# A change to a kernel

A Trainium2 kernel in Tile for eight cores. Each change is traced through the code before it is run; then its result is given, and at the end why.

## The inputs

From the reference program:

~~~python
kernel_name = 'mk_conv_preact_d1_conv_nchw64_r2_faa51e'
_drawn_inputs = setup_float32
def setup_float32(seed: int=0):
    np.random.seed(seed)
    _w = jnp.asarray
    def _rec_inputs():
        import jax
        import jax.numpy as jnp
        _gk = jax.random.key(0)
        x = 7.22e-05 + 1 * jax.random.normal(jax.random.fold_in(_gk, 1), (32, 32, 32, 32), jnp.float32)
        return x
    x = _rec_inputs()
    def _L0_conv_setup():
        import jax, jax.numpy as jnp
        import numpy as np
        PS = 8
        E = 8
        def patchify(x, ps):
            B, C, h, w = x.shape
            nv, nh = (h // ps, w // ps)
            xp = jnp.pad(x, ((0, 0), (0, 0), (1, 1), (1, 1)))
            k = ps + 2
            iv = jnp.arange(nv)[:, None] * ps + jnp.arange(k)[None, :]
            ih = jnp.arange(nh)[:, None] * ps + jnp.arange(k)[None, :]
            win = xp[:, :, iv[:, None, :, None], ih[None, :, None, :]]
            return win.reshape(B * nv * nh, C, k, k)
        def unpatchify(y, h, w, ps):
            y = y[:, :, 1:-1, 1:-1]
            nv, nh = (h // ps, w // ps)
            C = y.shape[1]
            p = y.reshape(-1, C, nv * nh, ps * ps)
            B = p.shape[0]
            p = p.transpose(0, 1, 3, 2)
            p = p.reshape(B, C, ps, ps, nv, nh)
            p = p.transpose(0, 1, 4, 2, 5, 3)
            return p.reshape(B, C, h, w)
        key = jax.random.key(0)
        k1, k2, k3 = jax.random.split(key, 3)
        C = 32
        x = jax.random.normal(k1, (32, C, 32, 32), dtype=jnp.float32)
        Wg = jax.random.normal(k2, (C, E), dtype=jnp.float32) * 0.05
        bg = jnp.zeros((E,), dtype=jnp.float32)
        Wexp = jax.random.normal(k3, (E, C, C, 3, 3), dtype=jnp.float32) * 0.05
        bexp = jnp.zeros((E, C), dtype=jnp.float32)
        return {'x': x, 'Wg': Wg, 'bg': bg, 'Wexp': Wexp, 'bexp': bexp}
    _L0_conv_all = _L0_conv_setup()
    _L0_conv_in = {k: v for k, v in _L0_conv_all.items() if k in ('Wg', 'bg', 'Wexp', 'bexp')}
    del _L0_conv_all
    return {'x': x, 'L0_conv_Wg': _L0_conv_in['Wg'], 'L0_conv_bg': _L0_conv_in['bg'], 'L0_conv_Wexp': _L0_conv_in['Wexp'], 'L0_conv_bexp': _L0_conv_in['bexp']}
def setup_float32(seed=0):
    import zlib
    import numpy as np
    out = dict(_drawn_inputs(seed))
    spreads = {'L0_conv_bg': (0.0, 0.1), 'L0_conv_bexp': (0.0, 0.8)}
    factors = {}
    for name, (base, spread) in spreads.items():
        noise = np.random.default_rng([zlib.crc32(name.encode()), seed]).standard_normal(out[name].shape)
        drawn = base * np.exp(spread * noise) if base else spread * noise
        out[name] = jnp.asarray(drawn.astype(out[name].dtype))
    for name, factor in factors.items():
        out[name] = (out[name] * factor).astype(out[name].dtype)
    return out
def setup_inputs():
    return {k: jnp.asarray(v).astype(jnp.bfloat16) for k, v in setup_float32(0).items()}
~~~

## The kernel

This version passes the check below.

~~~python
import numpy as np
import ml_dtypes
import concourse.tile as tile
import concourse.bass as bass
from concourse import mybir
from concourse.libnrt import (
    PhysicalAddress,
    get_dma_mask_from_physical,
    logical_to_physical_core_id,
)
BF = mybir.dt.bfloat16
F32 = mybir.dt.float32
A = mybir.AluOpType
AF = mybir.ActivationFunctionType
AX = mybir.AxisListType
def input_shard_spec():
    return {"x": (("core_a", "core_b", "hbm"), None, None, None)}
def _consts():
    eye = np.eye(128, dtype=np.float32)
    c8 = np.zeros((128, 8), np.float32)
    ind = np.zeros((128, 8, 5, 5), np.float32)
    seln = np.zeros((128, 2, 100), np.float32)
    dmask = np.zeros((128, 2, 25), np.float32)
    cnt = np.zeros((128, 5, 5), np.float32)
    for p in range(128):
        c8[p, p % 8] = 1.0
        for k in range(8):
            h, w = (128 * k + p) // 32, (128 * k + p) % 32
            for nv in range(5):
                for nh in range(5):
                    if 8 * nv - 1 <= h <= 8 * nv + 8 and 8 * nh - 1 <= w <= 8 * nh + 8:
                        ind[p, k, nv, nh] = 1.0
        b, c0 = p // 32, p % 32
        for n0 in range(25):
            m = 25 * c0 + n0
            dn = m // 32 - (25 * c0) // 32
            dmask[p, dn, n0] = 0.01
            seln[p, dn, 4 * (m // 32) + b] = 1.0
    cnt[:] = ind.sum(axis=(0, 1))[None]
    tie = np.tile(np.arange(8, 0, -1, dtype=np.float32), (128, 1))
    perm = np.zeros((128, 128), np.float32)
    for k in range(2):
        for b in range(4):
            for c in range(16):
                perm[32 * b + 16 * k + c, 64 * k + 16 * b + c] = 1.0
    cb = np.concatenate([eye, c8, ind.reshape(128, 200), perm], axis=1)
    cf = np.concatenate(
        [seln.reshape(128, 200), cnt.reshape(128, 25), dmask.reshape(128, 50), tie], axis=1
    )
    return cb.astype(ml_dtypes.bfloat16), cf.astype(np.float32)
def kernel(tc, ins, outs):
    nc = tc.nc
    x, wexp, bexp = ins["x"], ins["L0_conv_Wexp"], ins["L0_conv_bexp"]
    wg, bg = ins["L0_conv_Wg"], ins["L0_conv_bg"]
    out = outs[0]
    cb_np, cf_np = _consts()
    cbd = nc.inline_tensor(cb_np, name="cbd")
    cfd = nc.inline_tensor(cf_np, name="cfd")
    V, S, G, T = nc.vector, nc.scalar, nc.gpsimd, nc.tensor
    D = nc.dram_tensor("win_scratch", [800, 400], BF)
    D2 = nc.dram_tensor("wg_scratch", [3200, 8], BF)
    E = mybir.EngineType
    with (
        tc.sbuf_pool(name="sb", bufs=1) as sb,
        tc.psum_pool(name="pc", bufs=8) as pc,
        tc.manual_schedule(engines={E.PE, E.Activation, E.DVE, E.Pool, E.SP}),
    ):
        def bank():
            return pc.tile([128, 512], F32, name="ps")
        xt = sb.tile([128, 1024], BF, name="xt")
        cb = sb.tile([128, 464], BF, name="cb")
        cf = sb.tile([128, 283], F32, name="cf")
        wt = sb.tile([128, 576], BF, name="wt")
        wgs = sb.tile([128, 25, 8], BF, name="wgs")
        bgr = sb.tile([100, 8], BF, name="bgr")
        bm = sb.tile([64, 32], BF, name="bm")
        xw = sb.tile([128, 5, 5, 10, 10], BF, name="xw")
        wv = wexp.rearrange("e co ci kh kw -> (e co ci kh kw)").rearrange(
            "(ec r f) -> r ec f", r=2, f=576
        )
        eps = sb.tile([128, 1], F32, name="eps")
        V.memset(eps[:], 1e-5)
        for k in range(2):
            nc.sync.dma_start(
                out=xt[:, 512 * k:512 * k + 512],
                in_=x.rearrange("b c h w -> (b c) (h w)")[:, 512 * k:512 * k + 512],
            )
        nc.scalar.dma_start(
            out=D2[:, :].rearrange("(n c) e -> n (c e)", n=100),
            in_=wg[:, :].rearrange("c e -> (c e)").unsqueeze(0).to_broadcast([100, 256]),
        )
        nc.scalar.dma_start(out=cb[:], in_=cbd[:, :])
        nc.sync.dma_start(out=cf[:], in_=cfd[:, :])
        G.memset(bm[:], 0.0)
        G.memset(xw[:].rearrange("p v h r c -> p (v h r c)"), 0.0)
        nc.sync.dma_start(out=wgs[:], in_=D2[:, :].rearrange("(p n) e -> p n e", n=25))
        for r in range(2):
            nc.sync.dma_start(out=wt[64 * r:64 * r + 64, :], in_=wv[r])
        nc.sync.dma_start(out=bgr[:], in_=bg[:].unsqueeze(0).to_broadcast([100, 8]))
        nc.sync.dma_start(out=bm[0:64:8, :], in_=bexp[:, :])
        eye = cb[:, 0:128]
        c8 = cb[:, 128:136]
        ind = cb[:, 136:336].rearrange("p (k n) -> p k n", k=8)
        perm = cb[:, 336:464]
        seln = cf[:, 0:200].rearrange("p (d n) -> p d n", d=2)
        cnt = cf[:, 200:225]
        dmask = cf[:, 225:275].rearrange("p (d n) -> p d n", d=2)
        tie = cf[0:100, 275:283]
        warm = sb.tile([128, 2], F32, name="warm")
        S.activation(warm[:, 0:1], eps[:], AF.Sqrt)
        xT = sb.tile([128, 8, 128], BF, name="xT")
        st = sb.tile([128, 2, 6], F32, name="st")
        mv = sb.tile([128, 2], F32, name="mv")
        sd = sb.tile([128, 1], F32, name="sd")
        rs = sb.tile([128, 1], F32, name="rs")
        nmr = sb.tile([128, 1], F32, name="nmr")
        q = sb.tile([128, 25], F32, name="q")
        xps = []
        for k2 in range(2):
            ps = bank()
            xps.append(ps)
            for k in range(4):
                kk = 4 * k2 + k
                T.matmul(
                    ps[:, 128 * k:128 * k + 128], xt[:, 128 * kk:128 * kk + 128], eye,
                    start=(k == 0), stop=(k == 3), skip_group_check=True,
                )
        for k in range(2):
            V.bn_stats(out=st[:, k, :], in_=xt[:, 512 * k:512 * k + 512])
        V.bn_aggr(out=mv[:], in_=st[:])
        def xt_evac(k2):
            S.activation(
                xT[:, 4 * k2:4 * k2 + 4, :],
                xps[k2][:].rearrange("p (k m) -> p k m", k=4),
                AF.Copy,
            )
        xt_evac(0)
        S.activation(sd[:], mv[:, 1:2], AF.Sqrt, bias=eps[:])
        xt_evac(1)
        V.tensor_scalar(out=q[:], in0=cnt, scalar1=mv[:, 0:1], scalar2=None, op0=A.mult)
        V.reciprocal(rs[:], sd[:])
        V.tensor_scalar(
            out=nmr[:], in0=mv[:, 0:1], scalar1=rs[:], scalar2=-1.0, op0=A.mult, op1=A.mult
        )
        Fp = bank()
        for k in range(8):
            T.matmul(Fp[:, 0:25], xT[:, k, :], ind[:, k, :], start=(k == 0), stop=(k == 7))
        xv = xt[:].rearrange("p (v r h j) -> p v h r j", v=4, r=8, h=4)
        def norm(eng, o_, i_):
            eng.tensor_scalar(
                out=o_, in0=i_, scalar1=mv[:, 0:1], scalar2=rs[:], op0=A.subtract, op1=A.mult
            )
        G_halo = (xw[:, 0:4, 0:3, 1:9, 9], xv[:, :, 1:4, :, 0])
        norm(G, *G_halo)
        for nv in range(2):
            norm(V, xw[:, nv, 0:4, 1:9, 1:9], xv[:, nv])
        for nv in range(2, 4):
            S.activation(
                xw[:, nv, 0:4, 1:9, 1:9], xv[:, nv], AF.Identity, bias=nmr[:], scale=rs[:]
            )
        norm(V, xw[:, 0:4, 1:5, 1:9, 0], xv[:, :, :, :, 7])
        V.tensor_copy(xw[:, 1:5, :, 0, :], xw[:, 0:4, :, 8, :])
        S.activation(xw[:, 0:3, :, 9, :], xw[:, 1:4, :, 1, :], AF.Copy)
        S.activation(warm[:, 1:2], sd[:], AF.Exp)
        Z = sb.tile([96, 25, 4, 10, 10], BF, name="Z")
        Dw = D[:, :].rearrange("(c n) (b f) -> b c n f", n=25, b=4)
        Dr = D[:, :].rearrange("(n c) f -> c n f", c=32)
        for k, (c0, c1) in enumerate(((0, 17), (17, 32))):
            for b in range(4):
                eng = nc.sync if b % 2 == 0 else nc.gpsimd
                eng.dma_start(
                    out=Dw[b, c0:c1],
                    in_=xw[32 * b + c0:32 * b + c1].rearrange("p v h r c -> p (v h) (r c)"),
                )
        for n0, n1 in ((0, 13), (13, 25)):
            for kh in range(3):
                nc.sync.dma_start(
                    out=Z[32 * kh:32 * kh + 32, n0:n1].rearrange("p n b r c -> p n (b r c)")[
                        :, :, 0:380
                    ],
                    in_=Dr[:, n0:n1, 10 * kh:10 * kh + 380],
                )
        Fc = sb.tile([128, 25], F32, name="Fc")
        V.tensor_tensor(out=Fc[:], in0=Fp[:, 0:25], in1=q[:], op=A.subtract)
        Fm = sb.tile([128, 2, 25], F32, name="Fm")
        V.scalar_tensor_tensor(
            out=Fm[:], in0=Fc[:].unsqueeze(1).to_broadcast([128, 2, 25]), scalar=rs[:],
            in1=dmask, op0=A.mult, op1=A.mult,
        )
        pr1 = sb.tile([128, 2, 8, 25], F32, name="pr1")
        V.tensor_tensor(
            out=pr1[:],
            in0=Fm[:].unsqueeze(2).to_broadcast([128, 2, 8, 25]),
            in1=wgs[:].rearrange("p n e -> p e n").unsqueeze(1).to_broadcast([128, 2, 8, 25]),
            op=A.mult,
        )
        pr2 = sb.tile([128, 2, 8], F32, name="pr2")
        V.tensor_reduce(out=pr2[:], in_=pr1[:], axis=AX.X, op=A.add)
        lgp = bank()
        for d in range(2):
            T.matmul(
                lgp[0:100, 0:8], seln[:, d, :], pr2[:, d, :], start=(d == 0), stop=(d == 1)
            )
        lg = sb.tile([100, 8], F32, name="lg")
        V.tensor_tensor(out=lg[:], in0=lgp[0:100, 0:8], in1=bgr[:], op=A.add)
        mx = sb.tile([100, 1], F32, name="mx")
        V.tensor_reduce(out=mx[:], in_=lg[:], axis=AX.X, op=A.max)
        d_ = sb.tile([100, 8], F32, name="d_")
        V.tensor_scalar(out=d_[:], in0=lg[:], scalar1=mx[:], scalar2=None, op0=A.subtract)
        eq = sb.tile([100, 8], F32, name="eq")
        V.scalar_tensor_tensor(
            out=eq[:], in0=d_[:], scalar=0.0, in1=tie, op0=A.is_ge, op1=A.mult
        )
        m2 = sb.tile([100, 1], F32, name="m2")
        V.tensor_reduce(out=m2[:], in_=eq[:], axis=AX.X, op=A.max)
        ohr = sb.tile([100, 2, 8, 8], BF, name="ohr")
        V.tensor_scalar(
            out=ohr[:],
            in0=eq[:].unsqueeze(1).unsqueeze(3).to_broadcast([100, 2, 8, 8]),
            scalar1=m2[:], scalar2=None, op0=A.is_equal,
        )
        ex = sb.tile([100, 8], F32, name="ex")
        sm = sb.tile([100, 1], F32, name="sm")
        S.activation(ex[:], d_[:], AF.Exp, accum_out=sm[:])
        pr = sb.tile([100, 1], F32, name="pr")
        V.reciprocal(pr[:], sm[:])
        dg = sb.tile([100, 100], BF, name="dg")
        S.activation(dg[:], eye[0:100, 0:100], AF.Copy, scale=pr[:])
        ohp = bank()
        T.matmul(ohp[:, 0:100], ohr[:].rearrange("p r e c -> p (r e c)"), dg[:])
        oh = sb.tile([128, 100], BF, name="oh")
        S.activation(oh[:], ohp[:, 0:100], AF.Copy)
        PR = ((0, 52), (52, 100))
        BD = []
        for k, (p0, p1_) in enumerate(PR):
            t = sb.tile([128, 8, p1_ - p0], BF, name=f"BD{k}")
            BD.append(t)
        def block_diag(k):
            p0, p1_ = PR[k]
            n_ = p1_ - p0
            V.tensor_tensor(
                out=BD[k][:],
                in0=ohp[:, p0:p1_].unsqueeze(1).to_broadcast([128, 8, n_]),
                in1=c8.unsqueeze(2).to_broadcast([128, 8, n_]),
                op=A.mult,
            )
        WS = [
            sb.tile([96, 3, 32, p1_ - p0], BF, name=f"WS{k}") for k, (p0, p1_) in enumerate(PR)
        ]
        Y = sb.tile([128, 2, 832], BF, name="Y")
        YT = sb.tile([128, 2, 2, 400], BF, name="YT")
        recv = sb.tile([128, 2, 2, 8, 256], BF, name="recv")
        alt = [0]
        def select(k, kw):
            np_ = PR[k][1] - PR[k][0]
            for qq in range(2):
                pss = [bank() for _ in range(2)]
                for kh in range(3):
                    for r in range(2):
                        o = qq * 288 + kh * 3 + kw
                        T.matmul(
                            pss[r][32 * kh:32 * kh + 32, 0:8 * np_],
                            wt[64 * r:64 * r + 64, o:o + 280:9],
                            BD[k][64 * r:64 * r + 64, :, :],
                            start=True, stop=True, skip_group_check=True,
                            tile_position=(64 * r, 32 * kh),
                        )
                for r in range(2):
                    src = pss[r][0:96, 0:8 * np_].rearrange("p (c n) -> p c n", c=8)
                    dst = WS[k][:, kw, :, :].rearrange("p (c s) n -> p s c n", s=4)[
                        :, 2 * r + qq
                    ]
                    if alt[0] % 9 in (0, 2, 4, 6, 8):
                        S.activation(dst, src, AF.Copy)
                    else:
                        V.tensor_copy(dst, src)
                    alt[0] += 1
        def slots(k):
            base = 13 * k
            ls = [
                [(base + 4 * g + j, b, j) for j in range(4)] for g in range(3) for b in range(4)
            ]
            if k == 0:
                ls.append([(12, b, b) for b in range(4)])
            return ls
        Bs = sb.tile([128, 25], F32, name="Bs")
        def bias():
            Bp = bank()
            for k in range(2):
                for j in range(4):
                    T.matmul(
                        Bp[32 * j:32 * j + 32, 13 * k:13 * k + 12],
                        bm[:],
                        oh[0:64, 52 * k:52 * k + 48].rearrange(
                            "p (g j b) -> p j g b", g=3, j=4
                        )[:, j],
                        start=True, stop=True, skip_group_check=True,
                    )
            for j in range(4):
                T.matmul(
                    Bp[32 * j:32 * j + 32, 12:13], bm[:], oh[0:64, 48 + j:49 + j],
                    start=True, stop=True, skip_group_check=True,
                )
            V.tensor_copy(Bs[:], Bp[:, 0:25])
        yps = {}
        def conv(k, g):
            sl = slots(k)[4 * g:4 * g + 4]
            if g % 2 == 0:
                yps[k, g // 2] = bank()
            yp = yps[k, g // 2]
            o = 256 * (g % 2)
            w = 64 * len(sl)
            for i, ps_ in enumerate(sl):
                for kw in range(3):
                    for n, b, lane in ps_:
                        T.matmul(
                            yp[32 * lane:32 * lane + 32, o + 64 * i:o + 64 * i + 64],
                            WS[k][:, kw, :, 4 * n + b - PR[k][0]],
                            Z[:, n, b, 0:8, kw:kw + 8],
                            start=(kw == 0), stop=(kw == 2), skip_group_check=True,
                            tile_position=(0, 32 * lane),
                        )
            s0 = 13 * k + 4 * g
            if len(sl) == 1:
                S.activation(
                    Y[:, k, 768:832], yp[:, o:o + 64], AF.Identity, bias=Bs[:, s0:s0 + 1]
                )
                return
            V.tensor_tensor(
                out=Y[:, k, 256 * g:256 * g + w].rearrange("p (g f) -> p g f", f=64),
                in0=yp[:, o:o + w].rearrange("p (g f) -> p g f", f=64),
                in1=Bs[:, s0:s0 + len(sl)].unsqueeze(2).to_broadcast([128, len(sl), 64]),
                op=A.add,
            )
        tps = {}
        def turn(k, g):
            if g == 0:
                tps[k] = [bank(), bank()]
            for b in range(4):
                o, bl = 64 * (b // 2), b % 2
                tp = tps[k][bl]
                if g == 3:
                    l = slice(32 * b, 32 * b + 32)
                    T.matmul(
                        tp[o:o + 64, 384:416], Y[l, 0, 768:832], eye[l, l],
                        start=True, stop=True, skip_group_check=True,
                        tile_position=(32 * b, o),
                    )
                    continue
                T.matmul(
                    tp[o:o + 64, 128 * g:128 * g + 128],
                    Y[:, k, 64 * (4 * g + b):64 * (4 * g + b) + 64],
                    eye,
                    start=True, stop=True, skip_group_check=True,
                )
        def turn_out(k):
            tp = tps[k]
            lo, w = (0, 400) if k == 0 else (16, 384)
            S.activation(YT[:, k, 0, lo:lo + w], tp[0][:, 0:w], AF.Relu)
            V.tensor_scalar(
                out=YT[:, k, 1, lo:lo + w], in0=tp[1][:, 0:w], scalar1=0.0, scalar2=None,
                op0=A.max,
            )
            if k == 0:
                for bl in range(2):
                    S.activation(YT[:, 1, bl, 0:16], tp[bl][:, 400:416], AF.Relu)
        fps = {}
        def resid(k):
            fp = fps[k] = bank()
            for v in range(4):
                for bh in range(2):
                    o = 64 * k + 32 * bh
                    T.matmul(
                        fp[32 * v:32 * v + 32, 256 * bh:256 * bh + 256], perm[:, o:o + 32],
                        xt[:, 256 * v:256 * v + 256],
                        start=(bh == 0), stop=False, skip_group_check=True,
                    )
        def fin(k):
            fp = fps[k]
            for nh in range(4):
                for v in range(4):
                    n = 5 * v + nh
                    T.matmul(
                        fp[32 * v:32 * v + 32, :].rearrange(
                            "p (b i m j) -> p m b i j", b=2, i=8, m=4
                        )[:, nh],
                        YT[:, k, :, :].rearrange("p b m -> p (b m)")[:, n:n + 776:25],
                        eye,
                        start=False, stop=(nh == 3), skip_group_check=True,
                    )
            V.tensor_copy(recv[:, k, 0, 0, :], fp[:, 0:256])
            S.activation(recv[:, k, 1, 0, :], fp[:, 256:512], AF.Copy)
        with tc.collective(
            replica_groups=[list(range(8))], shared_outs=[recv[:]], sems=4
        ) as cc:
            block_diag(0)
            block_diag(1)
            select(0, 0)
            select(0, 1)
            select(0, 2)
            bias()
            select(1, 0)
            resid(0)
            for g in range(4):
                conv(0, g)
            select(1, 1)
            select(1, 2)
            for g in range(4):
                turn(0, g)
            turn_out(0)
            conv(1, 0)
            fin(0)
            resid(1)
            conv(1, 1)
            conv(1, 2)
            for g in range(3):
                turn(1, g)
            turn_out(1)
            fin(1)
            for arm in tc.SwitchCoreId([E.Pool], n=512):
                r = arm.logical % 8
                base = arm.logical - r
                if r == 0:
                    cc.wait_entry_barrier(synchronizes=[])
                    continue
                tgt = logical_to_physical_core_id(base, arm.node_id_4 & 1, trn_type="TRN2")
                mask = get_dma_mask_from_physical(arm.pa.phys, tgt)
                pa = PhysicalAddress.from_phys(tgt)
                for k in range(2):
                    for bh in range(2):
                        cc.remote_dma(
                            recv[:, k, bh, r, :], recv[:, k, bh, 0, :],
                            remote_sem=cc.sems[2 * k + bh],
                            pid=pa.pnc, routing_id=pa.rid, dma_engine_mask=mask,
                        )
            ov = out.rearrange(
                "(r h l) (k c) (v i) w -> k h v l c r (i w)", r=8, h=2, l=2, k=2, v=4
            )
            qs = [nc.sync, nc.scalar, nc.gpsimd]
            i = 0
            for arm in tc.SwitchCoreId([E.Pool, E.SP, E.Activation], n=512):
                if arm.logical % 8 != 0:
                    continue
                for k in range(2):
                    for bh in range(2):
                        cc.wait_inc(
                            cc.sems[2 * k + bh], 16 * 3 + 8 * 4, acquire=[recv[:, k, bh]]
                        )
                        for v in range(4):
                            for l in range(2):
                                p0 = 32 * v + 16 * l
                                qs[i % 3].dma_start(
                                    out=ov[k, bh, v, l], in_=recv[p0:p0 + 16, k, bh, :, :]
                                )
                                i += 1
~~~

## The check

Each version is built for the chip and then run in the instruction-level simulator with its race detector on. The run must end, and the outputs must be finite and agree with the reference within bounds. A version can fail by a data race, a semaphore race, a deadlock, NaN or inf, wrong values, a read of memory that it has not written, or a refusal by the build. The simulator fills memory that was never written with NaN and refuses most reads of bytes that still belong to an earlier tile. Tile gives a tile its slot at its first write; tiles of one tag take their slots in the order in which the code first writes them, while other ready work may be reordered; a deadlock over slots is found when the kernel is built.

## Change 1, to the kernel above

~~~diff
--- before.py
+++ after.py
@@ -38,12 +38,7 @@
             seln[p, dn, 4 * (m // 32) + b] = 1.0
     cnt[:] = ind.sum(axis=(0, 1))[None]
     tie = np.tile(np.arange(8, 0, -1, dtype=np.float32), (128, 1))
-    perm = np.zeros((128, 128), np.float32)
-    for k in range(2):
-        for b in range(4):
-            for c in range(16):
-                perm[32 * b + 16 * k + c, 64 * k + 16 * b + c] = 1.0
-    cb = np.concatenate([eye, c8, ind.reshape(128, 200), perm], axis=1)
+    cb = np.concatenate([eye, c8, ind.reshape(128, 200)], axis=1)
     cf = np.concatenate(
         [seln.reshape(128, 200), cnt.reshape(128, 25), dmask.reshape(128, 50), tie], axis=1
     )
@@ -68,7 +63,7 @@
         def bank():
             return pc.tile([128, 512], F32, name="ps")
         xt = sb.tile([128, 1024], BF, name="xt")
-        cb = sb.tile([128, 464], BF, name="cb")
+        cb = sb.tile([128, 336], BF, name="cb")
         cf = sb.tile([128, 283], F32, name="cf")
         wt = sb.tile([128, 576], BF, name="wt")
         wgs = sb.tile([128, 25, 8], BF, name="wgs")
@@ -85,23 +80,27 @@
                 out=xt[:, 512 * k:512 * k + 512],
                 in_=x.rearrange("b c h w -> (b c) (h w)")[:, 512 * k:512 * k + 512],
             )
-        nc.scalar.dma_start(
+        nc.sync.dma_start(out=cb[:], in_=cbd[:, :])
+        nc.sync.dma_start(
             out=D2[:, :].rearrange("(n c) e -> n (c e)", n=100),
             in_=wg[:, :].rearrange("c e -> (c e)").unsqueeze(0).to_broadcast([100, 256]),
         )
-        nc.scalar.dma_start(out=cb[:], in_=cbd[:, :])
         nc.sync.dma_start(out=cf[:], in_=cfd[:, :])
         G.memset(bm[:], 0.0)
         G.memset(xw[:].rearrange("p v h r c -> p (v h r c)"), 0.0)
-        nc.sync.dma_start(out=wgs[:], in_=D2[:, :].rearrange("(p n) e -> p n e", n=25))
         for r in range(2):
             nc.sync.dma_start(out=wt[64 * r:64 * r + 64, :], in_=wv[r])
-        nc.sync.dma_start(out=bgr[:], in_=bg[:].unsqueeze(0).to_broadcast([100, 8]))
-        nc.sync.dma_start(out=bm[0:64:8, :], in_=bexp[:, :])
+        nc.sync.dma_start(out=wgs[:], in_=D2[:, :].rearrange("(p n) e -> p n e", n=25))
+        nc.gpsimd.dma_start(out=bgr[:], in_=bg[:].unsqueeze(0).to_broadcast([100, 8]))
+        nc.gpsimd.dma_start(out=bm[0:64:8, :], in_=bexp[:, :])
+        xr = sb.tile([128, 2, 2, 256], BF, name="xr")
+        xrv = x.rearrange("(h l) (k c) (v i) w -> k l (c v) h (i w)", l=2, k=2, v=4)
+        for k in range(2):
+            for l in range(2):
+                nc.gpsimd.dma_start(out=xr[64 * l:64 * l + 64, k], in_=xrv[k, l])
         eye = cb[:, 0:128]
         c8 = cb[:, 128:136]
         ind = cb[:, 136:336].rearrange("p (k n) -> p k n", k=8)
-        perm = cb[:, 336:464]
         seln = cf[:, 0:200].rearrange("p (d n) -> p d n", d=2)
         cnt = cf[:, 200:225]
         dmask = cf[:, 225:275].rearrange("p (d n) -> p d n", d=2)
@@ -134,17 +133,12 @@
                 xps[k2][:].rearrange("p (k m) -> p k m", k=4),
                 AF.Copy,
             )
+        S.activation(sd[:], mv[:, 1:2], AF.Sqrt, bias=eps[:])
         xt_evac(0)
-        S.activation(sd[:], mv[:, 1:2], AF.Sqrt, bias=eps[:])
-        xt_evac(1)
-        V.tensor_scalar(out=q[:], in0=cnt, scalar1=mv[:, 0:1], scalar2=None, op0=A.mult)
         V.reciprocal(rs[:], sd[:])
         V.tensor_scalar(
             out=nmr[:], in0=mv[:, 0:1], scalar1=rs[:], scalar2=-1.0, op0=A.mult, op1=A.mult
         )
-        Fp = bank()
-        for k in range(8):
-            T.matmul(Fp[:, 0:25], xT[:, k, :], ind[:, k, :], start=(k == 0), stop=(k == 7))
         xv = xt[:].rearrange("p (v r h j) -> p v h r j", v=4, r=8, h=4)
         def norm(eng, o_, i_):
             eng.tensor_scalar(
@@ -152,22 +146,24 @@
             )
         G_halo = (xw[:, 0:4, 0:3, 1:9, 9], xv[:, :, 1:4, :, 0])
         norm(G, *G_halo)
-        for nv in range(2):
+        for nv in range(3):
             norm(V, xw[:, nv, 0:4, 1:9, 1:9], xv[:, nv])
-        for nv in range(2, 4):
-            S.activation(
-                xw[:, nv, 0:4, 1:9, 1:9], xv[:, nv], AF.Identity, bias=nmr[:], scale=rs[:]
-            )
+        S.activation(xw[:, 3, 0:4, 1:9, 1:9], xv[:, 3], AF.Identity, bias=nmr[:], scale=rs[:])
+        xt_evac(1)
+        Fp = bank()
+        for k in range(8):
+            T.matmul(Fp[:, 0:25], xT[:, k, :], ind[:, k, :], start=(k == 0), stop=(k == 7))
         norm(V, xw[:, 0:4, 1:5, 1:9, 0], xv[:, :, :, :, 7])
         V.tensor_copy(xw[:, 1:5, :, 0, :], xw[:, 0:4, :, 8, :])
         S.activation(xw[:, 0:3, :, 9, :], xw[:, 1:4, :, 1, :], AF.Copy)
+        V.tensor_scalar(out=q[:], in0=cnt, scalar1=mv[:, 0:1], scalar2=None, op0=A.mult)
         S.activation(warm[:, 1:2], sd[:], AF.Exp)
         Z = sb.tile([96, 25, 4, 10, 10], BF, name="Z")
         Dw = D[:, :].rearrange("(c n) (b f) -> b c n f", n=25, b=4)
         Dr = D[:, :].rearrange("(n c) f -> c n f", c=32)
         for k, (c0, c1) in enumerate(((0, 17), (17, 32))):
             for b in range(4):
-                eng = nc.sync if b % 2 == 0 else nc.gpsimd
+                eng = nc.sync
                 eng.dma_start(
                     out=Dw[b, c0:c1],
                     in_=xw[32 * b + c0:32 * b + c1].rearrange("p v h r c -> p (v h) (r c)"),
@@ -205,25 +201,25 @@
         V.tensor_tensor(out=lg[:], in0=lgp[0:100, 0:8], in1=bgr[:], op=A.add)
         mx = sb.tile([100, 1], F32, name="mx")
         V.tensor_reduce(out=mx[:], in_=lg[:], axis=AX.X, op=A.max)
-        d_ = sb.tile([100, 8], F32, name="d_")
-        V.tensor_scalar(out=d_[:], in0=lg[:], scalar1=mx[:], scalar2=None, op0=A.subtract)
+        nmx = sb.tile([100, 1], F32, name="nmx")
+        S.activation(nmx[:], mx[:], AF.Copy, scale=-1.0)
+        ex = sb.tile([100, 8], F32, name="ex")
+        sm = sb.tile([100, 1], F32, name="sm")
+        S.activation(ex[:], lg[:], AF.Exp, bias=nmx[:], accum_out=sm[:])
         eq = sb.tile([100, 8], F32, name="eq")
         V.scalar_tensor_tensor(
-            out=eq[:], in0=d_[:], scalar=0.0, in1=tie, op0=A.is_ge, op1=A.mult
+            out=eq[:], in0=lg[:], scalar=mx[:], in1=tie, op0=A.is_ge, op1=A.mult
         )
         m2 = sb.tile([100, 1], F32, name="m2")
         V.tensor_reduce(out=m2[:], in_=eq[:], axis=AX.X, op=A.max)
+        pr = sb.tile([100, 1], F32, name="pr")
+        V.reciprocal(pr[:], sm[:])
         ohr = sb.tile([100, 2, 8, 8], BF, name="ohr")
         V.tensor_scalar(
             out=ohr[:],
             in0=eq[:].unsqueeze(1).unsqueeze(3).to_broadcast([100, 2, 8, 8]),
             scalar1=m2[:], scalar2=None, op0=A.is_equal,
         )
-        ex = sb.tile([100, 8], F32, name="ex")
-        sm = sb.tile([100, 1], F32, name="sm")
-        S.activation(ex[:], d_[:], AF.Exp, accum_out=sm[:])
-        pr = sb.tile([100, 1], F32, name="pr")
-        V.reciprocal(pr[:], sm[:])
         dg = sb.tile([100, 100], BF, name="dg")
         S.activation(dg[:], eye[0:100, 0:100], AF.Copy, scale=pr[:])
         ohp = bank()
@@ -248,7 +244,7 @@
             sb.tile([96, 3, 32, p1_ - p0], BF, name=f"WS{k}") for k, (p0, p1_) in enumerate(PR)
         ]
         Y = sb.tile([128, 2, 832], BF, name="Y")
-        YT = sb.tile([128, 2, 2, 400], BF, name="YT")
+        YT = sb.tile([128, 2, 2, 256], BF, name="YT")
         recv = sb.tile([128, 2, 2, 8, 256], BF, name="recv")
         alt = [0]
         def select(k, kw):
@@ -333,58 +329,56 @@
                 op=A.add,
             )
         tps = {}
+        def turn_12(k):
+            for b in range(4):
+                o, bl = 64 * (b // 2), b % 2
+                l = 32 * b
+                c = 384 if k == 0 else 0
+                T.matmul(
+                    tps[k][bl][o:o + 64, c:c + 16], Y[l:l + 32, 0, 768:832],
+                    eye[l:l + 32, l + 16 * k:l + 16 * k + 16],
+                    start=True, stop=True, skip_group_check=True,
+                    tile_position=(l, o),
+                )
         def turn(k, g):
             if g == 0:
                 tps[k] = [bank(), bank()]
             for b in range(4):
                 o, bl = 64 * (b // 2), b % 2
-                tp = tps[k][bl]
-                if g == 3:
-                    l = slice(32 * b, 32 * b + 32)
-                    T.matmul(
-                        tp[o:o + 64, 384:416], Y[l, 0, 768:832], eye[l, l],
-                        start=True, stop=True, skip_group_check=True,
-                        tile_position=(32 * b, o),
-                    )
-                    continue
+                c = 128 * g + 16 * k
                 T.matmul(
-                    tp[o:o + 64, 128 * g:128 * g + 128],
+                    tps[k][bl][o:o + 64, c:c + 128],
                     Y[:, k, 64 * (4 * g + b):64 * (4 * g + b) + 64],
                     eye,
                     start=True, stop=True, skip_group_check=True,
                 )
         def turn_out(k):
-            tp = tps[k]
-            lo, w = (0, 400) if k == 0 else (16, 384)
-            S.activation(YT[:, k, 0, lo:lo + w], tp[0][:, 0:w], AF.Relu)
-            V.tensor_scalar(
-                out=YT[:, k, 1, lo:lo + w], in0=tp[1][:, 0:w], scalar1=0.0, scalar2=None,
-                op0=A.max,
-            )
-            if k == 0:
-                for bl in range(2):
-                    S.activation(YT[:, 1, bl, 0:16], tp[bl][:, 400:416], AF.Relu)
+            turn_12(k)
+            for bl in range(2):
+                dst = YT[:, k, bl, :].rearrange("p (c v n) -> p c v n", c=16, v=4)
+                src = tps[k][bl][:, 0:400].rearrange("p (c v n) -> p c v n", c=16, v=5)[
+                    :, :, 0:4, 0:4
+                ]
+                if bl == 0:
+                    S.activation(dst, src, AF.Relu)
+                else:
+                    V.tensor_scalar(out=dst, in0=src, scalar1=0.0, scalar2=None, op0=A.max)
         fps = {}
         def resid(k):
             fp = fps[k] = bank()
-            for v in range(4):
-                for bh in range(2):
-                    o = 64 * k + 32 * bh
-                    T.matmul(
-                        fp[32 * v:32 * v + 32, 256 * bh:256 * bh + 256], perm[:, o:o + 32],
-                        xt[:, 256 * v:256 * v + 256],
-                        start=(bh == 0), stop=False, skip_group_check=True,
-                    )
+            T.matmul(
+                fp[:], eye, xr[:, k].rearrange("p h f -> p (h f)"),
+                start=True, stop=False, skip_group_check=True,
+            )
         def fin(k):
             fp = fps[k]
             for nh in range(4):
-                for v in range(4):
-                    n = 5 * v + nh
+                for bl in range(2):
                     T.matmul(
-                        fp[32 * v:32 * v + 32, :].rearrange(
+                        fp[64 * bl:64 * bl + 64, :].rearrange(
                             "p (b i m j) -> p m b i j", b=2, i=8, m=4
                         )[:, nh],
-                        YT[:, k, :, :].rearrange("p b m -> p (b m)")[:, n:n + 776:25],
+                        YT[:, k, bl, nh::4],
                         eye,
                         start=False, stop=(nh == 3), skip_group_check=True,
                     )
@@ -395,17 +389,15 @@
         ) as cc:
             block_diag(0)
             block_diag(1)
-            select(0, 0)
-            select(0, 1)
-            select(0, 2)
+            for kw in range(3):
+                select(0, kw)
             bias()
-            select(1, 0)
+            for kw in range(3):
+                select(1, kw)
             resid(0)
             for g in range(4):
                 conv(0, g)
-            select(1, 1)
-            select(1, 2)
-            for g in range(4):
+            for g in range(3):
                 turn(0, g)
             turn_out(0)
             conv(1, 0)
@@ -434,10 +426,8 @@
                             pid=pa.pnc, routing_id=pa.rid, dma_engine_mask=mask,
                         )
             ov = out.rearrange(
-                "(r h l) (k c) (v i) w -> k h v l c r (i w)", r=8, h=2, l=2, k=2, v=4
-            )
-            qs = [nc.sync, nc.scalar, nc.gpsimd]
-            i = 0
+                "(r h l) (k c) (v i) w -> k h l (c v) r (i w)", r=8, h=2, l=2, k=2, v=4
+            )
             for arm in tc.SwitchCoreId([E.Pool, E.SP, E.Activation], n=512):
                 if arm.logical % 8 != 0:
                     continue
@@ -446,10 +436,7 @@
                         cc.wait_inc(
                             cc.sems[2 * k + bh], 16 * 3 + 8 * 4, acquire=[recv[:, k, bh]]
                         )
-                        for v in range(4):
-                            for l in range(2):
-                                p0 = 32 * v + 16 * l
-                                qs[i % 3].dma_start(
-                                    out=ov[k, bh, v, l], in_=recv[p0:p0 + 16, k, bh, :, :]
-                                )
-                                i += 1
+                        for l in range(2):
+                            (nc.sync, nc.scalar)[l].dma_start(
+                                out=ov[k, bh, l], in_=recv[64 * l:64 * l + 64, k, bh, :, :]
+                            )
~~~

### Trace

1. The diff, hunk by hunk.
 - `_consts`: drops `perm`; `cb` goes from 464 to 336 columns.
 - Loads: `cb` and the `D2` write move to sync; `wgs` follows `wt`; `bgr` and `bm` move to gpsimd. New tile `xr` [128,2,2,256] gets four gpsimd loads.
 - Statistics: `sd` precedes `xt_evac(0)`; `xt_evac(1)` and the `Fp` matmuls come after the normalisation; `q` comes later.
 - Norm: V takes `nv` 0..2, ACT takes 3.
 - Window stores into `D` all go on sync.
 - Softmax: `d_` is replaced by `nmx` used as a bias; `eq` compares `lg` with `mx`; `pr` moves up.
 - `YT` shrinks to 256 columns; `turn_12` is new; `turn`, `turn_out`, `resid` and `fin` are rewritten.
 - Order: all `select(1, kw)` run before `resid(0)`.
 - Output: `ov` is regrouped, with two DMAs per (k, bh) on sync and scalar.

2. `cb`: 128 + 8 + 200 = 336 columns, and the last slice is `ind = cb[:, 136:336]`. The only users of `perm` were in the old `resid`, which is gone. Closed.

3. Does `wgs` read `D2` before it is written? Both DMAs are now on sync, and the Trainium skill says two DMAs on one queue are not ordered for a read after a write; the completion semaphore is needed. The kernel writes no such waits itself; Tile records RAW dependences and emits the semaphores for them. `D2` is an ordinary DRAM tensor written through `D2[:, :]` and read through `D2[:, :]`, and the kept `D` write to `Z` read has the same need. The edge is a data edge on the same tensor, so the wait comes with it. Sync order puts the write first, so no cycle arises. The `D` stores are likewise all issued before the `Z` loads.

4. Pool queue order: memset `bm`, memset `xw`, `bgr`, the `bm` rows, `xr` four times, then `norm(G, ...)`. The `bm` DMA overwrites rows 0, 8, ..., 56 after the memset (WAW, tracked). `G_halo` waits for `rs` from V, and V up to `rs` waits only for ACT `sd`. No cycle.

5. `xr` layout. Local x is [4,32,32,32], with `(h l)` h=2, `(k c)` c=16, `(v i)` i=8. Strides: c 1024, v 256, so `(c v)` merges to stride 256 over 64; `(i w)` is contiguous over 256. Source `xrv[k, l]` is [64,2,256]; destination `xr[64*l:64*l+64, k]` is [64,2,256]. Loops: (k,l) = (0,0), (0,1), (1,0), (1,1) fill both halves of both k. So partition 64l+4c+v, column 256h+32i+w holds batch 2h+l, channel 16k+c. Every byte is written before `resid` reads it.

6. Statistics order. ACT: `warm`, `sd`, `xt_evac(0)`, norm of row 3, `xt_evac(1)`. `sd` needs `mv`, which V makes from `xt` alone. Row 3 needs `nmr` and `rs`, both after `sd` on V. Can V's `tensor_copy(xw[:, 1:5, :, 0, :], ...)` wait in a circle? It needs row 3 from ACT and the halo from Pool, and both need only earlier V results. PE needs `xt_evac(1)` for `Fp` k=4..7; ACT reaches it without needing PE beyond `xps`. `q` is written before `Fc` reads it. No circle.

7. Coverage of `xw`: rows 0, 1, 2 by V and row 3 by ACT, each [128,4,8,8], the same shape as `xv[:, nv]`. Together they are the four rows as before, so the padded windows are complete.

8. Softmax. `nmx` = -mx, [100,1]; `ex` = exp(lg + nmx), and `accum_out` gives the sum. `eq` is `(lg >= mx) * tie`; mx is the exact maximum of the same fp32 `lg`, so the winner gives 1 and ties resolve by `tie`. V's `pr` waits for ACT's `sm`, and ACT's Exp waits for V's earlier `mx`. Scalars are [100,1] fp32 on matching partitions. Same values as before.

9. `turn` and `turn_12`. The flattened patch index is m = 32n + co, with k=0 holding m 0..399 and k=1 400..799. For k=0: g=0 writes columns 0..127, g=2 writes 256..383, and `turn_12(0)` writes 384..399 with `eye[l:l+32, l:l+16]`, that is co 0..15 of n=12. For k=1: `turn_12(1)` writes 0..15 with co 16..31 (m 400..415), g=0 writes 16..143, g=2 writes 272..399. For b=0..3, o = 0, 0, 64, 64 and bl = 0, 1, 0, 1. Both halves of both banks get all 400 columns; nothing unwritten is read.

10. Does `start=True` in `turn_12` spoil neighbours? The Trainium skill says it clears bits, not data, and no later matmul accumulates in `tps`. Different row tiles: consecutive b alternate banks, and b=0 against b=2 in one bank use partitions 0..63 against 64..127, so different quadrants. The row tile change after `turn(k, 2)` in the same quadrants remains: b=2 and b=3 of g=2 touch partitions 64..127 of the two banks, then `turn_12` b=0 goes to 0..63. The last full-row matmul on 0..63 of bank 0 is g=2, b=0, four issues earlier. `turn_12` b=2 also comes four issues after g=2, b=2. The skill says MATMULs start and complete in program order, yet it gives different row tiles no same-bank safety; here a full 128-row matmul holds every row group, so a 32-row matmul cannot run beside it in a distinct group. No conflict follows.

11. `Y[l:l+32, 0, 768:832]` exists: `conv(0, 3)` runs the one-slot branch, with lane b = batch b, before `turn_out(0)`.

12. `turn_out`: 400 = 16·5·5, sliced to v<4, n<4, gives [128,16,4,4]; the destination is 16·4·4 = 256. Three free dims. ACT reads bank `tps[k][0]`, V reads `tps[k][1]`. All of `YT` is written.

13. `fin`: `YT[:, k, bl, nh::4]` has 64 columns, indices 4(4c+v)+nh, so output row 64bl+4c+v, agreeing with `xr`. YT row 64h+8i+j against `eye` gives 128 outputs in order (b i j), as in `[:, nh]`. The old column 25c+5v+nh is the same element. `resid` starts the whole bank over 128 partitions and 512 columns, so every bit is set, and each column gets exactly one addition per half. M=64 at partitions 0 and 64 is a legal column position.

14. Banks (8): by the end of `select(1, 2)` only copies are pending. Then come `fps0`, yps00, yps01, tps0 twice, yps10, `fps1`, yps11: eight. Free for the two tps1 banks are, among others, the slot of `fps0`, whose last use, `fin(0)`, is earlier in PE order, and that of yps00, long evacuated. In `select`, four banks per call drain to ACT and V without waiting on later PE work. No slot cycle.

15. Output. `ov[k, bh, l]` is [64,8,256], with c stride 1024 and v stride 256 merging; `recv[64*l:64*l+64, k, bh]` is [64,8,256] with partition 4c+v. Batch is 4r+2h+l. Wait value 48+32 = 80, sems and senders are unchanged; each DMA follows the `wait_inc` that acquires its slice. Pool stays in the switch without DMAs.

16. Weighing. The riskiest new access is the relabelled partition 64l+4c+v shared by `xr`, `fin` and `ov`; `YT[:, k, bl, nh::4]` closes it. Next is `D2` to `wgs` on one queue, closed by Tile's tracked data edge. No fault was found; the forecast is a pass.

Verdict before the run: it passes the check (chance of passing: 88 in 100).

### Result

The version passed the check.

## Why change 1 passed

A near version read memory that it had not written, or went out of bounds:

~~~text
concourse.bass_interp.WorkerFailure: Worker process crashed during simulation: 1 (exit code 1), 2 (exit code 1), 3 (exit code 1), 4 (exit code 1), 5 (exit code 1), 6 (exit code 1), 7 (exit code 1), 8 (exit code 1)
Worker 1 raised RuntimeError: Attempt to read data for sbuf tensor xT_131 (id: 17) accessed memory that's uninitialized
(The other workers' errors are in this exception's `raised`, and on stderr.)
~~~

From that version to this one:

~~~diff
--- before.py
+++ after.py
@@ -140,7 +140,4 @@
             out=nmr[:], in0=mv[:, 0:1], scalar1=rs[:], scalar2=-1.0, op0=A.mult, op1=A.mult
         )
-        Fp = bank()
-        for k in range(8):
-            T.matmul(Fp[:, 0:25], xT[:, k, :], ind[:, k, :], start=(k == 0), stop=(k == 7))
         xv = xt[:].rearrange("p (v r h j) -> p v h r j", v=4, r=8, h=4)
         def norm(eng, o_, i_):
@@ -154,4 +151,7 @@
         S.activation(xw[:, 3, 0:4, 1:9, 1:9], xv[:, 3], AF.Identity, bias=nmr[:], scale=rs[:])
         xt_evac(1)
+        Fp = bank()
+        for k in range(8):
+            T.matmul(Fp[:, 0:25], xT[:, k, :], ind[:, k, :], start=(k == 0), stop=(k == 7))
         norm(V, xw[:, 0:4, 1:5, 1:9, 0], xv[:, :, :, :, 7])
         V.tensor_copy(xw[:, 1:5, :, 0, :], xw[:, 0:4, :, 8, :])
~~~

The most delicate move is `xt_evac(1)`, which change 1 puts after the row 3 normalisation. It writes `xT[:, 4:8, :]`, and the `Fp` loop reads `xT[:, k, :]` for k = 0 to 7. The passing code holds because `Fp = bank()` and its eight matmuls now stand below `xt_evac(1)`. Tile takes a read-after-write wait from the accesses already traced, so each read has its writer before it.

In the near version the loop stood just below `nmr`, when only `xt_evac(0)` had been written. Slices 0 to 3 had a writer; slices 4 to 7 had none, so no wait could be made for them, and the later evacuation could only be ordered after the read. The message names `xT_131` as uninitialized, which fits. It does not name the instruction; the matmul with k = 4 is the likely first one.

The deciding rule rests on the code's order and on Tile's dependence tracking; the message confirms the effect. Before change 1, both evacuations stood above the loop.

The relabelling of partitions also agrees: `xr`, `fin` and `ov` all use partition 64l + 4c + v, and `YT[:, k, bl, nh::4]` picks index 16c + 4v + nh.

The trace in hindsight. Steps 5 and 13 settle the layout. Step 6 comes nearest to the near fault but, for `xT`, asks only about a circle (for `q` it does check that the write comes first); it lists `xt_evac(1)` and the need of `Fp` for k=4..7 without testing that the writer is traced first.

Step 1, "come after the normalisation", holds for the four row normalisations and the halo only: the V `norm` of `xw[:, 0:4, 1:5, 1:9, 0]` stands below the `Fp` loop. Step 4, "V up to `rs` waits only for ACT `sd`": `bn_stats` also waits for the `xt` loads. Step 6, "both need only earlier V results": row 3 and the halo also read `xt`, and the halo follows Pool's memset. Step 14, "whose last use, `fin(0)`, is earlier in PE order": the last uses of `fps0` are a V copy and an ACT copy to `recv`. None of these makes a circle.

The pass settles the `D2` and slot doubts for the simulator; the row-tile argument of step 10 is not run on a chip.

To carry over. When an evacuation in a Tile kernel is moved later, check every slice that a following loop reads: its writer must stand above the read in the code, or no read-after-write wait is made.
